# A change to a kernel

A Trainium2 kernel in raw Bass. Each change is traced through the code before it is run; then its result is given, and at the end why.

## The inputs

From the reference program:

~~~python
kernel_name = 'mk_xattn_ffn_d1_seqx_r4_d457e2'
~~~

The reference program's inputs, by name, type and shape:

~~~text
x: float32 [4, 512, 512]
ctx_1024: float32 [4, 512, 256]
L0_xattn_Wq: float32 [128, 256]
L0_xattn_bq: float32 [128]
L0_xattn_Wk: float32 [128, 256]
L0_xattn_bk: float32 [128]
L0_ffn_gate_w: float32 [8, 512]
L0_ffn_w_gate: float32 [8, 512, 352]
L0_ffn_w_up: float32 [8, 512, 352]
L0_ffn_w_down: float32 [8, 352, 512]
L0_ffn_sw_gate: float32 [512, 1408]
L0_ffn_sw_up: float32 [512, 1408]
L0_ffn_sw_down: float32 [1408, 512]
L0_ffn_shared_gate_w: float32 [512, 1]
~~~

## The kernel

This version passes the check below. Parts that the changes do not touch are left out, as marked.

~~~python
from contextlib import ExitStack
import concourse.bass as bass
from concourse import mybir
ALU = mybir.AluOpType
ACT = mybir.ActivationFunctionType
AX = mybir.AxisListType
F32 = mybir.dt.float32
F16 = mybir.dt.float16
BF16 = mybir.dt.bfloat16
P = 128
HI, LO = 0, 1
PAIRS = ((HI, HI), (HI, LO), (LO, HI))
# ... lines 13 to 26 stand in the diff
    (4, "gate"): [("x", 1)],
    (4, "up"): [("x", 2)],
    (4, "down"): [("x", 3)],
    (5, "gate"): [("attn", 0)],
    (5, "up"): [("attn", 1)],
    (5, "down"): [("attn", 2)],
    (6, "gate"): [("attn", 3)],
    (6, "up"): [("mix", 0)],
    (6, "down"): [("mix", 1)],
    (7, "gate"): [("mix", 2)],
    (7, "up"): [("mix", 3)],
    (7, "down"): [("stats2", 0)],
    (8, "start"): [("norm2", 0)],
    (8, "up"): [("h", 0)],
    (8, "down"): [("h", 1)],
    (9, "gate"): [("h", 2)],
# ... lines 43 to 49 stand in the diff
def build_xattn_moe(nc, x, ctx_in, w_q, b_q, w_k, b_k, gate_w, w_gate, w_up, w_down,
                    sw_gate, sw_up, sw_down, shared_gate_w, out, combine_dram):
    B, S, H = x.shape
    C = ctx_in.shape[2]
    E, _, I = w_gate.shape
    IS = sw_gate.shape[1]
    D = w_q.shape[0]
    RT = S // P
    KC = H // P
    CC = C // P
    EG = IS // I
    NG = E // EG + 1
    UT = IS // P
    NL = E + 1
    NC = NG * EG
    assert D == P and S == H and EG * I == IS and UT * P == IS and E % EG == 0
    EPS = 1e-5
    ATT_SCALE = 1024.0
    TURNS = CC + 3 * KC
    pieces = []
    for j in range(UT):
# ... lines 71 to 82 left out
    with ExitStack() as stack:
        def sb(name, shape, dt):
            return stack.enter_context(nc.sbuf_tensor(name, shape, dt))
        def sem(name):
            return stack.enter_context(nc.semaphore(name))
        bank = [stack.enter_context(nc.psum_tensor(f"bank{i}", [P, 512], F32)) for i in range(8)]
# ... lines 89 to 95 stand in the diff
        hT = sb("hT", [P, 2, KC, B * S], F16)
        weights = sb("weights", [P, UT, 2, 3, 512], BF16)
        staging = sb("staging", [P, 2, 3, 512], F32)
        ctx_sb = sb("ctx_sb", [P, RT, C], F32)
        normed = sb("normed", [P, RT, H], F32)
        xnT = sb("xnT", [P, 2, KC, S], F16)
        expo = sb("expo", [P, RT, S], F32)
        combineT = sb("combineT", [NC, S], F32)
        attn_space = sb("attn_space", [P, 2 * RT * S], F16)
        attnT = attn_space[:, :].rearrange("p (a t n) -> p a t n", a=2, t=RT)
# ... lines 106 to 113 left out
        wqk = sb("wqk", [P, 2, C], F32)
        wqkT = sb("wqkT", [P, 2, CC, P], F32)
        bqk = sb("bqk", [P, 2], F32)
        gw_rows = combineT[0:NL, :]
        gw_rest = sb("gw_rest", [P, 2, KC, NL], F32)
        gw3 = sb("gw3", [P, KC, 3, NL], BF16)
        ident = sb("ident", [P, P], F32)
        before = sb("before", [P, E, E], F32)
        minus_half = sb("minus_half", [P, RT], F32)
        stats = sb("stats", [P, 2, RT, 6], F32)
# ... lines 124 to 127 left out
        exp_sum = sb("exp_sum", [P, RT], F32)
        sum_scaled = sb("sum_scaled", [P, RT], F32)
        inv_sum = sb("inv_sum", [P, RT], F32)
        logits = sb("logits", [P, RT, NL], F32)
        top = sb("top", [P, RT], F32)
        exp_in = sb("exp_in", [P, RT, NL], F32)
        exp_out = sb("exp_out", [P, RT, NL], F32)
        soft_sum = sb("soft_sum", [P, RT], F32)
        soft_inv = sb("soft_inv", [P, RT], F32)
        probs = sb("probs", [P, RT, E], F32)
        compared = wqk[:, :, :].rearrange("p a (t e j) -> p a t e j", t=RT, e=E)
        greater, equal = compared[:, 0], compared[:, 1]
        rank = sb("rank", [P, RT, E], F32)
        top_sum = sb("top_sum", [P, RT], F32)
        top_inv = sb("top_inv", [P, RT], F32)
        gate_den = sb("gate_den", [P, RT], F32)
        gate_val = sb("gate_val", [P, RT], F32)
        combine = sb("combine", [P, RT, NC], F32)
# ... lines 146 to 152 stand in the diff
        consts_zeroed, consts_ready = sem("consts_zeroed"), sem("consts_ready")
        wqk_turned, wqkT_ready = sem("wqk_turned"), sem("wqkT_ready")
        gw_turned, gw_step = sem("gw_turned"), sem("gw_step")
        stats_done, aggr_done = [sem("stats_done1"), sem("stats_done2")], [sem("aggr_done1"), sem("aggr_done2")]
        var_ready, rstd_ready = [sem("var_ready1"), sem("var_ready2")], [sem("rstd_ready1"), sem("rstd_ready2")]
        normed_ready = [sem("normed_ready1"), sem("normed_ready2")]
        turned = sem("turned")
        ctxT_ready, qk_done, qk_ready = sem("ctxT_ready"), sem("qk_done"), sem("qk_ready")
        xhi_ready, xlo_ready = sem("xhi_ready"), sem("xlo_ready")
        energy_done, max_ready, exp_done = sem("energy_done"), sem("max_ready"), sem("exp_done")
        sum_ready, inv_ready = sem("sum_ready"), sem("inv_ready")
        attn_ready = sem("attn_ready")
        ahi_ready, alo_ready = sem("ahi_ready"), sem("alo_ready")
        mix_done, added = sem("mix_done"), sem("added")
        hhi_ready, hlo_ready = sem("hhi_ready"), sem("hlo_ready")
        logits_done, logits_read = sem("logits_done"), sem("logits_read")
        r_step, exp_in_ready, r_exp = sem("r_step"), sem("exp_in_ready"), sem("r_exp")
        combine_ready, combine_turned, combineT_ready = sem("combine_ready"), sem("combine_turned"), sem("combineT_ready")
        high_split, split = sem("high_split"), sem("split")
# ... lines 172 to 178 stand in the diff
        def turn_count(b, stage):
            return b * TURNS + {"ctx": 0, "x": CC, "attn": CC + KC, "h": CC + 2 * KC}[stage]
        block = stack.enter_context(nc.Block())
        @block.sync
        def _(sp):
            rows_t = rows[:, :].rearrange("p (t h) -> p t h", h=H)
# ... lines 185 to 198 stand in the diff
                    sp.wait_ge(split, n - 1)
                slot = n % 2
                if g < NG - 1:
                    for kind, w in ((GATE, w_gate), (UP, w_up)):
                        dst = staging[:, slot, kind, :].rearrange("p (k u) -> p k u", k=KC)
                        for p0, p1, e in pieces[j]:
                            u0 = j * P + p0 - e * I
                            src = w[g * EG + e, :, u0:u0 + p1 - p0].rearrange("(k p) u -> p k u", p=P)
                            sp.dma_start(dst[:, :, p0:p1], src).then_inc(staged[slot], 16)
                    src = w_down.rearrange("e i h -> (e i) h")[(g * UT + j) * P:(g * UT + j + 1) * P, :]
                else:
                    for kind, w in ((GATE, sw_gate), (UP, sw_up)):
                        sp.dma_start(staging[:, slot, kind, :].rearrange("p (k u) -> p k u", k=KC),
                                     w[:, j * P:(j + 1) * P].rearrange("(k p) u -> p k u", p=P)
                                     ).then_inc(staged[slot], 16)
                    src = sw_down[j * P:(j + 1) * P, :]
                sp.dma_start(staging[:, slot, DOWN, :], src).then_inc(staged[slot], 16)
            def load_group(g):
                for j in range(UT):
                    load_unit_tile(g, j)
            def share_combine(b):
                sp.wait_ge(combineT_ready, b + 1)
                sp.dma_start(combine_dram[:, b * S:(b + 1) * S], combineT[:, :]).then_inc(combine_stored, 16)
                sp.wait_ge(combine_stored, 16 * (b + 1))
            def load_combine(g, t):
                n = g * B + t
                if n:
# ... lines 226 to 232 stand in the diff
            for j in range(EARLY, UT):
                load_unit_tile(0, j)
            for t in range(1, B):
# ... lines 236 to 249 stand in the diff
            nc.gpsimd.memset(before[:, :, :], 1.0).then_inc(consts_zeroed, 1)
            nc.gpsimd.memset(minus_half[:, :], -0.5).then_inc(consts_ready, 1)
            pool.wait_ge(consts_zeroed, 2)
            nc.gpsimd.affine_select(out=ident[:, :], in_=ident[:, :], compare_op=ALU.not_equal, fill=1.0,
                                    base=0, pattern=[[-1, P]], channel_multiplier=1).then_inc(consts_ready, 1)
            nc.gpsimd.affine_select(out=before[:, :, :], in_=before[:, :, :], compare_op=ALU.is_gt, fill=0.0,
                                    base=0, pattern=[[1, E], [-1, E]], channel_multiplier=0).then_inc(consts_ready, 1)
            arrived = [0, 0]
            def split_unit_tile(g, j):
                slot = (g * UT + j) % 2
                n_dmas = 3 if g == NG - 1 else 1 + 2 * len(pieces[j])
# ... lines 261 to 267 stand in the diff
                                        ALU.subtract).then_inc(split, 1)
            def inverse_deviation(which, b):
                pool.wait_ge(var_ready[which], b + 1)
                nc.gpsimd.tensor_tensor(rstd[:, which, :], var_eps[:, which, :], minus_half[:, :],
# ... lines 272 to 281 stand in the diff
                split_unit_tile(0, j)
            inverse_deviation(1, 1)
            for b in range(2, B):
                inverse_deviation(0, b)
                inverse_deviation(1, b)
            for g in range(1, NG):
                for j in range(UT):
                    split_unit_tile(g, j)
        @block.scalar
        def _(act):
            def load_context(b):
                src = ctx_in[0] if isinstance(b, int) else ctx_in[bass.ds(b, 1)].rearrange("b s c -> (b s) c")
                act.dma_start(ctx_sb[:, :, :], src.rearrange("(t p) c -> p t c", p=P)).then_inc(ctx_loaded, 16)
            def context_turned(b, c):
                act.wait_ge(turned, turn_count(b, "ctx") + c + 1)
                nc.scalar.copy(ctxT[:, c, :], att_bank(b, "ctx", c)[:, :]).then_inc(ctxT_ready, 1)
            def project(b, i):
                act.wait_ge(qk_done, 2 * b + i + 1)
                nc.scalar.activation((qT, kT)[i], att_bank(b, "qk", i)[:, :], ACT.Identity,
                                     bias=bqk[:, i:i + 1]).then_inc(qk_ready, 1)
            def exponential(b, n):
                act.wait_ge(max_ready, RT * b + n + 1)
                nc.scalar.activation(expo[:, n, :], att_bank(b, "energy", n)[:, :], ACT.Exp,
                                     bias=neg_max[:, n:n + 1],
                                     accum_out=exp_sum[:, n:n + 1]).then_inc(exp_done, 1)
            def x_high(b, c):
                act.wait_ge(turned, turn_count(b, "x") + c + 1)
                nc.scalar.copy(xnT[:, HI, c, :], att_bank(b, "x", c)[:, :]).then_inc(xhi_ready, 1)
            def attn_high(b, c):
                act.wait_ge(turned, turn_count(b, "attn") + c + 1)
                nc.scalar.copy(attnT[:, HI, c, :], att_bank(b, "attn", c)[:, :]).then_inc(ahi_ready, 1)
            def h_high(b, c):
                act.wait_ge(turned, turn_count(b, "h") + c + 1)
                nc.scalar.copy(hT[:, HI, c, bass.ds(b * S, S)], att_bank(b, "h", c)[:, :]).then_inc(hhi_ready, 1)
            def router_exp(b):
                act.wait_ge(exp_in_ready, b + 1)
                nc.scalar.activation(exp_out[:, :, :], exp_in[:, :, :], ACT.Exp).then_inc(r_exp, 1)
            load_context(0)
# ... lines 320 to 334 stand in the diff
                h_high(0, c)
            router_exp(0)
            def attention(j, point, b):
                for stage, i in AT_POINT.get((j, point), ()):
                    if stage == "load":
                        load_context(b)
                    elif stage == "ctx":
                        context_turned(b, i)
                    elif stage == "qk":
                        project(b, i)
                    elif stage == "energy":
                        exponential(b, i)
                    elif stage == "x":
                        x_high(b, i)
                    elif stage == "attn":
                        attn_high(b, i)
                    elif stage == "h":
                        h_high(b, i)
                    elif stage == "logits":
                        router_exp(b)
            def ffn_block(n, b=None):
                def beside(j, point):
                    if b is not None:
                        attention(j, point, b)
                for j in range(UT):
                    beside(j, "start")
                    act.wait_ge(gate_done, n * UT + j + 1)
                    act.wait_ge(prod_ready, n * UT + PRIME + j)
                    nc.scalar.activation(silu_sb[:, :], gate_ps[:, :], ACT.Silu).then_inc(silu_ready, 1)
# ... lines 364 to 370 stand in the diff
                ffn_block(t, t + 1)
            with act.Fori(B - 1, NG * B) as n:
                ffn_block(n)
        @block.vector
        def _(dve):
            def statistics(which, b):
                if which == 1:
                    dve.wait_ge(added, RT * b + RT)
                    nc.vector.memset(carrier[:, 1:2], 0.0)
# ... lines 380 to 385 stand in the diff
                    op = nc.vector.bn_aggr(mean_var[:, which, i, :], stats[:, which, i, :])
                op.then_inc(aggr_done[which], 1)
                dve.wait_ge(aggr_done[which], b + 1)
                nc.vector.tensor_scalar(var_eps[:, which, :], mean_var[:, which, :, 1], EPS, None,
                                        ALU.add).then_inc(var_ready[which], 1)
            def normalize(which, b):
                dve.wait_ge(rstd_ready[which], b + 1)
# ... lines 393 to 399 stand in the diff
                                        ALU.subtract).then_inc(xlo_ready, 1)
            def row_max(b, n):
# ... lines 402 to 417 stand in the diff
                                        ALU.subtract).then_inc(alo_ready, 1)
            def add_mix(b, i):
                dve.wait_ge(mix_done, RT * b + i + 1)
                nc.vector.scalar_tensor_tensor(out=row_tile(b, i), in0=att_bank(b, "mix", i)[:, :],
                                               scalar=1.0 / ATT_SCALE, in1=row_tile(b, i),
                                               op0=ALU.mult, op1=ALU.add).then_inc(added, 1)
            def h_low(b, c):
                dve.wait_ge(hhi_ready, KC * b + c + 1)
                cols = bass.ds(b * S, S)
                nc.vector.tensor_tensor(hT[:, LO, c, cols], att_bank(b, "h", c)[:, :], hT[:, HI, c, cols],
                                        ALU.subtract).then_inc(hlo_ready, 1)
            def step(op, b, k):
                op.then_inc(r_step, 1)
                dve.wait_ge(r_step, ROUTE_STEPS * b + k)
            def over_tile(a):
                return a[:, :].unsqueeze(2).broadcast_to([P, RT, E])
            def read_logits(b):
                dve.wait_ge(logits_done, b + 1)
                parts = att_bank(b, "logits", 0)[:, 0:RT * 3 * NL].rearrange("p (t a e) -> p t e a", t=RT, a=3)
                nc.vector.tensor_reduce(logits[:, :, :], parts, AX.X, ALU.add).then_inc(logits_read, 1)
                dve.wait_ge(logits_read, b + 1)
                step(nc.vector.tensor_reduce(top[:, :], logits[:, :, 0:E], AX.X, ALU.max), b, 1)
                nc.vector.tensor_scalar(exp_in[:, :, E], logits[:, :, E], -1.0, None, ALU.mult)
                nc.vector.tensor_tensor(exp_in[:, :, 0:E], logits[:, :, 0:E], over_tile(top),
                                        ALU.subtract).then_inc(exp_in_ready, 1)
            def route(b):
                dve.wait_ge(r_exp, b + 1)
                nc.vector.tensor_scalar(gate_den[:, :], exp_out[:, :, E], 1.0, None, ALU.add)
                step(nc.vector.tensor_reduce(soft_sum[:, :], exp_out[:, :, 0:E], AX.X, ALU.add), b, 2)
                nc.vector.reciprocal(gate_val[:, :], gate_den[:, :])
                step(nc.vector.reciprocal(soft_inv[:, :], soft_sum[:, :]), b, 3)
# ... lines 449 to 460 stand in the diff
                                             .broadcast_to([P, RT, E * E]), ALU.mult), b, 6)
                step(nc.vector.tensor_tensor(greater.rearrange("p t e j -> p (t e j)"),
                                             greater.rearrange("p t e j -> p (t e j)"),
                                             equal.rearrange("p t e j -> p (t e j)"), ALU.add), b, 7)
                step(nc.vector.tensor_reduce(rank[:, :, :], greater, AX.X, ALU.add), b, 8)
                step(nc.vector.scalar_tensor_tensor(out=rank[:, :, :], in0=rank[:, :, :], scalar=TOP_K - 0.5,
                                                    in1=probs[:, :, :], op0=ALU.is_lt, op1=ALU.mult), b, 9)
                step(nc.vector.tensor_reduce(top_sum[:, :], rank[:, :, :], AX.X, ALU.add), b, 10)
                step(nc.vector.reciprocal(top_inv[:, :], top_sum[:, :]), b, 11)
                nc.vector.tensor_tensor(combine[:, :, 0:E], rank[:, :, :], over_tile(top_inv),
# ... lines 471 to 478 stand in the diff
            dve.sem_inc(down_done, PRIME)
            dve.sem_inc(block_summed, PRIME)
            dve.wait_ge(x0_loaded, 16)
            statistics(0, 0)
            normalize(0, 0)
            gw_ps = bank[3][:, 0:KC * NL].rearrange("p (k e) -> p k e", k=KC)
# ... lines 485 to 489 left out
            nc.vector.tensor_copy(gw3[:, :, 1, :], gw_rest[:, 0, :, :]).then_inc(gw_step, 1)
            dve.wait_ge(gw_step, 3)
            nc.vector.tensor_tensor(gw_rest[:, 1, :, :], gw_rest[:, 0, :, :], gw3[:, :, 1, :],
# ... lines 493 to 515 stand in the diff
                    if stage == "stats1":
                        statistics(0, b)
                    elif stage == "norm1":
                        normalize(0, b)
# ... lines 520 to 526 stand in the diff
                        attn_low(b, i)
                    elif stage == "mix":
                        add_mix(b, i)
                    elif stage == "stats2":
                        statistics(1, b)
                    elif stage == "norm2":
                        normalize(1, b)
                    elif stage == "h":
                        h_low(b, i)
                    elif stage == "logits":
# ... lines 537 to 544 stand in the diff
                        attention(j, point, b)
                for j in range(UT):
                    beside(j, "start")
                    beside(j, "gate")
                    dve.wait_ge(up_done, n * UT + j + 1)
                    dve.wait_ge(silu_ready, n * UT + PRIME + j + 1)
                    if j > 0:
                        dve.wait_ge(hid_lo, n * UT + j)
# ... lines 553 to 558 stand in the diff
                            op = nc.vector.tensor_tensor(prod[a:z, :], prod[a:z, :], combine_b[a:z, e, :], ALU.mult)
                    op.then_inc(scaled, 1)
                    beside(j, "up")
                    dve.wait_ge(hid_hi, n * UT + j + 1)
# ... lines 563 to 574 stand in the diff
        def _(pe):
            def turn_context(b, c):
                if c == 0:
                    pe.wait_ge(ctx_loaded, 16 * b + 16)
                if not isinstance(b, int):
                    pe.wait_ge((logits_read, combineT_ready)[c], b)
                for i in range(RT):
                    op = nc.tensor.transpose(att_bank(b, "ctx", c)[:, i * P:(i + 1) * P],
                                             ctx_sb[:, i, c * P:(c + 1) * P], ident[:, :])
                op.then_inc(turned, 1)
            def project(b, i):
                pe.wait_ge(ctxT_ready, CC * b + CC)
                for c in range(CC):
                    op = nc.tensor.matmul(att_bank(b, "qk", i)[:, :], wqkT[:, i, c, :], ctxT[:, c, :],
                                          start=(c == 0), stop=(c == CC - 1))
                op.then_inc(qk_done, 1)
            def energy(b, n):
                if n == 0:
                    pe.wait_ge(qk_ready, 2 * b + 2)
                elif n >= 2 and not isinstance(b, int):
                    pe.wait_ge(exp_done, RT * b + n - 1)
                nc.tensor.matmul(att_bank(b, "energy", n)[:, :], qT[:, n * P:(n + 1) * P], kT,
# ... lines 597 to 603 stand in the diff
                    else:
                        pe.wait_ge(xlo_ready, KC * b + c - 1)
                for i in range(RT):
                    op = nc.tensor.transpose(att_bank(b, "x", c)[:, i * P:(i + 1) * P],
                                             normed[:, i, c * P:(c + 1) * P], ident[:, :])
# ... lines 609 to 615 stand in the diff
                    else:
                        pe.wait_ge(alo_ready, KC * b + c - 1)
                for m in range(RT):
# ... lines 619 to 624 stand in the diff
                    pe.wait_ge(alo_ready, RT * b + RT)
# ... lines 626 to 639 stand in the diff
                    op = nc.tensor.transpose(att_bank(b, "h", c)[:, i * P:(i + 1) * P],
                                             normed[:, i, c * P:(c + 1) * P], ident[:, :])
                op.then_inc(turned, 1)
            def router_logits(b):
                pe.wait_ge(hlo_ready, KC * b + KC)
                for i in range(RT):
                    for c in range(KC):
                        for part in (HI, LO):
                            op = nc.tensor.matmul(att_bank(b, "logits", 0)[:, i * 3 * NL:(i + 1) * 3 * NL],
                                                  hT[:, part, c, bass.ds(b * S + i * P, P)],
                                                  gw3[:, c, :, :].rearrange("p a e -> p (a e)"),
                                                  start=(c == 0 and part == HI), stop=(c == KC - 1 and part == LO))
                op.then_inc(logits_done, 1)
            def turn_combine(b):
                pe.wait_ge(combine_ready, b + 1)
                for i in range(RT):
                    op = nc.tensor.transpose(att_bank(b, "combine", 0)[0:NC, i * P:(i + 1) * P],
# ... lines 657 to 663 stand in the diff
                                             wqk[:, i, c * P:(c + 1) * P], ident[:, :])
            op.then_inc(wqk_turned, 1)
            for c in range(CC):
                turn_context(0, c)
            pe.wait_ge(gw_loaded, 32)
            for c in range(KC):
                op = nc.tensor.transpose(bank[3][:, c * NL:(c + 1) * NL], gw_rows[:, c * P:(c + 1) * P],
                                         ident[0:NL, 0:NL])
# ... lines 672 to 691 stand in the diff
                        turn_context(b, i)
                    elif stage == "qk":
                        project(b, i)
                    elif stage == "energy":
                        energy(b, i)
                    elif stage == "x":
                        turn_x(b, i)
                    elif stage == "attn":
                        turn_attn(b, i)
                    elif stage == "mix":
                        mix(b, i)
                    elif stage == "h":
# ... lines 704 to 711 stand in the diff
                        for s, (wp, hp) in enumerate(PAIRS):
                            op = nc.tensor.matmul(ps[:, :], weights[:, j, wp, kind, c * P:(c + 1) * P],
                                                  hT[:, hp, c, bass.ds(t * S, S)], start=(c == 0 and s == 0),
                                                  stop=(c == KC - 1 and s == len(PAIRS) - 1))
                    return op
# ... lines 717 to 729 stand in the diff
                for j in range(UT):
                    pe.wait_ge(split, g * UT + j + 1)
                    pe.wait_ge(silu_ready, n * UT + PRIME + j)
                    product(GATE, j, gate_ps).then_inc(gate_done, 1)
# ... lines 734 to 739 stand in the diff
                    beside(j, "down")
                for j in range(UT - 2, UT):
# ... lines 742 to 747 stand in the diff
        "L0_ffn_w_gate", "L0_ffn_w_up", "L0_ffn_w_down", "L0_ffn_sw_gate", "L0_ffn_sw_up", "L0_ffn_sw_down",
        "L0_ffn_shared_gate_w"]
# ... lines 750 to 765 left out
~~~

## The check

Each version is built for the chip and then run in the instruction-level simulator with its race detector on. The run must end, and the outputs must be finite and agree with the reference within bounds. A version can fail by a data race, a semaphore race, a deadlock, NaN or inf, wrong values, a read of memory that it has not written, or a refusal by the build. The simulator fills memory that was never written with NaN and refuses most reads of bytes that still belong to an earlier tile.

## Change 1, to the kernel above

~~~diff
--- before.py
+++ after.py
@@ -13,14 +13,14 @@
 TOP_K = 2
 EARLY = 5
 AT_POINT = {
-    (0, "start"): [("load", 0), ("stats1", 0)],
+    (0, "start"): [("load", 0)],
     (0, "up"): [("ctx", 0)],
+    (0, "down"): [("stats1", 0)],
     (1, "gate"): [("ctx", 1)],
     (1, "up"): [("qk", 0)],
-    (1, "down"): [("norm1", 0)],
     (2, "gate"): [("qk", 1)],
     (2, "up"): [("energy", 0)],
-    (2, "down"): [("energy", 1)],
+    (2, "down"): [("energy", 1), ("norm1", 0)],
     (3, "gate"): [("energy", 2)],
     (3, "up"): [("energy", 3)],
     (3, "down"): [("x", 0), ("scale", 0)],
@@ -43,7 +43,6 @@
     (9, "up"): [("h", 3)],
     (9, "down"): [("logits", 0)],
     (10, "gate"): [("route", 0)],
-    (10, "down"): [("combine", 0)],
 }
 ROUTE_STEPS = 11
 GATE, UP, DOWN = 0, 1, 2
@@ -89,7 +88,7 @@
         gate_ps, up_ps, out_ps = bank[2], bank[3], bank[4:8]
         def att_bank(b, stage, i):
             if isinstance(b, int) and b == 0:
-                first = {"ctx": 0, "qk": 2, "energy": 4, "x": 0, "attn": 4, "mix": 0, "h": 4, "logits": 0, "combine": 1}
+                first = {"ctx": 0, "qk": 6, "energy": 4, "x": 0, "attn": 4, "mix": 0, "h": 4, "logits": 0, "combine": 1}
                 return bank[first[stage] + i]
             return bank[1] if stage == "combine" else bank[i % 2]
         rows = sb("rows", [P, B * RT * H], F32)
@@ -146,7 +145,7 @@
         carrier = sb("carrier", [P, 2], F32)
         x0_loaded, x_rest_loaded = sem("x0_loaded"), sem("x_rest_loaded")
         ctx_loaded = sem("ctx_loaded")
-        wqk_loaded, gw_loaded = sem("wqk_loaded"), sem("gw_loaded")
+        wqk_loaded, bqk_loaded, gw_loaded = sem("wqk_loaded"), sem("bqk_loaded"), sem("gw_loaded")
         staged = [sem("staged0"), sem("staged1")]
         combine_stored = sem("combine_stored")
         combine_loaded, out_stored = sem("combine_loaded"), sem("out_stored")
@@ -172,7 +171,7 @@
         gate_done, up_done, down_done = sem("gate_done"), sem("up_done"), sem("down_done")
         silu_ready, prod_ready = sem("silu_ready"), sem("prod_ready")
         scaled, hid_hi, hid_lo = sem("scaled"), sem("hid_hi"), sem("hid_lo")
-        block_summed = sem("block_summed")
+        out_done, block_summed = sem("out_done"), sem("block_summed")
         PRIME = 1
         def row_tile(b, i):
             return rows[:, bass.ds((b * RT + i) * H, H)]
@@ -185,14 +184,6 @@
             def load_rows(b0, b1, x_sem):
                 sp.dma_start(rows_t[:, b0 * RT:b1 * RT, :],
                              x[b0:b1].rearrange("b (t p) h -> p (b t) h", p=P)).then_inc(x_sem, 16)
-            load_rows(0, 1, x0_loaded)
-            sp.dma_start(wqk[:, 0, :], w_q).then_inc(wqk_loaded, 16)
-            sp.dma_start(wqk[:, 1, :], w_k).then_inc(wqk_loaded, 16)
-            sp.dma_start(bqk[:, 0:1], b_q.rearrange("(p a) -> p a", a=1)).then_inc(wqk_loaded, 16)
-            sp.dma_start(bqk[:, 1:2], b_k.rearrange("(p a) -> p a", a=1)).then_inc(wqk_loaded, 16)
-            sp.dma_start(gw_rows[0:E, :], gate_w).then_inc(gw_loaded, 16)
-            sp.dma_start(gw_rows[E:NL, :], shared_gate_w.rearrange("h a -> a h")).then_inc(gw_loaded, 16)
-            load_rows(1, B, x_rest_loaded)
             def load_unit_tile(g, j):
                 n = g * UT + j
                 if n >= 2:
@@ -226,7 +217,17 @@
                     sp.wait_ge(scaled, UT * n)
                 src = combine_dram[g * EG:(g + 1) * EG, t * S:(t + 1) * S]
                 sp.dma_start(combine_b[:, :, :], src.partition_broadcast(P)).then_inc(combine_loaded, 16)
-            for j in range(EARLY):
+            sp.dma_start(wqk[:, 0, :], w_q).then_inc(wqk_loaded, 16)
+            sp.dma_start(wqk[:, 1, :], w_k).then_inc(wqk_loaded, 16)
+            load_rows(0, 1, x0_loaded)
+            sp.dma_start(bqk[:, 0:1], b_q.rearrange("(p a) -> p a", a=1)).then_inc(bqk_loaded, 16)
+            sp.dma_start(bqk[:, 1:2], b_k.rearrange("(p a) -> p a", a=1)).then_inc(bqk_loaded, 16)
+            sp.dma_start(gw_rows[0:E, :], gate_w).then_inc(gw_loaded, 16)
+            sp.dma_start(gw_rows[E:NL, :], shared_gate_w.rearrange("h a -> a h")).then_inc(gw_loaded, 16)
+            load_unit_tile(0, 0)
+            load_unit_tile(0, 1)
+            load_rows(1, B, x_rest_loaded)
+            for j in range(2, EARLY):
                 load_unit_tile(0, j)
             share_combine(0)
             load_combine(0, 0)
@@ -236,14 +237,18 @@
                 share_combine(t)
                 load_combine(0, t)
             for g in range(1, NG):
-                load_group(g)
-                for t in range(B):
+                for j in range(UT - 2):
+                    load_unit_tile(g, j)
+                load_combine(g, 0)
+                for j in range(UT - 2, UT):
+                    load_unit_tile(g, j)
+                for t in range(1, B):
                     load_combine(g, t)
             for t in range(B):
-                sp.wait_ge(block_summed, PRIME + B * (NG - 1) + t + 1)
-                sp.dma_start(out[t].rearrange("(t p) h -> p t h", p=P),
-                             rows_t[:, t * RT:(t + 1) * RT, :]).then_inc(out_stored, 16)
-            sp.wait_ge(out_stored, 16 * B)
+                for i in range(RT):
+                    sp.wait_ge(block_summed, PRIME + RT * (B * (NG - 1) + t) + i + 1)
+                    sp.dma_start(out[t, i * P:(i + 1) * P, :], row_tile(t, i)).then_inc(out_stored, 16)
+            sp.wait_ge(out_stored, 16 * B * RT)
         @block.gpsimd
         def _(pool):
             nc.gpsimd.memset(ident[:, :], 0.0).then_inc(consts_zeroed, 1)
@@ -261,7 +266,10 @@
                 arrived[slot] += 16 * n_dmas
                 pool.wait_ge(staged[slot], arrived[slot])
                 if g > 0:
-                    pool.wait_ge(down_done, PRIME + UT * (B * g - 1) + j + 1)
+                    if j < UT - 1:
+                        pool.wait_ge(down_done, PRIME + (UT - 1) * (B * g - 1) + j + 1)
+                    else:
+                        pool.wait_ge(block_summed, PRIME + RT * B * g)
                 nc.gpsimd.tensor_copy(weights[:, j, HI, :, :], staging[:, slot, :, :]).then_inc(high_split, 1)
                 pool.wait_ge(high_split, g * UT + j + 1)
                 nc.gpsimd.tensor_tensor(weights[:, j, LO, :, :], staging[:, slot, :, :], weights[:, j, HI, :, :],
@@ -272,10 +280,10 @@
                                         ALU.pow).then_inc(rstd_ready[which], 1)
             pool.wait_ge(consts_ready, 3)
             inverse_deviation(0, 0)
-            for j in range(0, 2):
+            for j in range(0, 3):
                 split_unit_tile(0, j)
             inverse_deviation(1, 0)
-            for j in range(2, EARLY):
+            for j in range(3, EARLY):
                 split_unit_tile(0, j)
             inverse_deviation(0, 1)
             for j in range(EARLY, UT):
@@ -320,15 +328,15 @@
             act.wait_ge(wqk_turned, 1)
             nc.scalar.copy(wqkT[:, :, :, :].rearrange("p a c d -> p (a c d)"),
                            bank[2][:, :]).then_inc(wqkT_ready, 1)
-            act.wait_ge(wqk_loaded, 64)
             for c in range(CC):
                 context_turned(0, c)
+            act.wait_ge(bqk_loaded, 32)
             for i in range(2):
                 project(0, i)
+            for c in range(KC):
+                x_high(0, c)
             for n in range(RT):
                 exponential(0, n)
-            for c in range(KC):
-                x_high(0, c)
             for c in range(KC):
                 attn_high(0, c)
             for c in range(KC):
@@ -364,7 +372,7 @@
                     beside(j, "gate")
                     beside(j, "up")
                     act.wait_ge(scaled, n * UT + j + 1)
-                    act.wait_ge(down_done, n * UT + PRIME + max(0, j - 2))
+                    act.wait_ge(down_done, n * (UT - 1) + PRIME + max(0, j - 2))
                     nc.scalar.copy(hidden[:, j % 3, HI, :], prod[:, :]).then_inc(hid_hi, 1)
                     beside(j, "down")
             with act.Fori(0, B - 1) as t:
@@ -380,6 +388,8 @@
                 for i in range(RT):
                     op = nc.vector.bn_stats(stats[:, which, i, :], row_tile(b, i))
                 op.then_inc(stats_done[which], 1)
+                variance(which, b)
+            def variance(which, b):
                 dve.wait_ge(stats_done[which], b + 1)
                 nc.vector.memset(carrier[:, 0:1], 0.0)
                 for i in range(RT):
@@ -393,7 +403,7 @@
                 for i in range(RT):
                     op = nc.vector.tensor_scalar(normed[:, i, :], row_tile(b, i), mean_var[:, which, i, 0:1],
                                                  rstd[:, which, i:i + 1], ALU.subtract, ALU.mult)
-                op.then_inc(normed_ready[which], 1)
+                    op.then_inc(normed_ready[which], 1)
             def x_low(b, c):
                 dve.wait_ge(xhi_ready, KC * b + c + 1)
                 nc.vector.tensor_tensor(xnT[:, LO, c, :], att_bank(b, "x", c)[:, :], xnT[:, HI, c, :],
@@ -402,16 +412,16 @@
                 dve.wait_ge(energy_done, RT * b + n + 1)
                 nc.vector.tensor_reduce(neg_max[:, n:n + 1], att_bank(b, "energy", n)[:, :], AX.X, ALU.max,
                                         negate=True).then_inc(max_ready, 1)
-            def scale_attn(b):
-                dve.wait_ge(exp_done, RT * b + RT)
-                nc.vector.tensor_scalar(sum_scaled[:, :], exp_sum[:, :], 1.0 / ATT_SCALE, None,
+            def scale_attn(b, n):
+                one = slice(n, n + 1)
+                dve.wait_ge(exp_done, RT * b + n + 1)
+                nc.vector.tensor_scalar(sum_scaled[:, one], exp_sum[:, one], 1.0 / ATT_SCALE, None,
                                         ALU.mult).then_inc(sum_ready, 1)
-                dve.wait_ge(sum_ready, b + 1)
-                nc.vector.reciprocal(inv_sum[:, :], sum_scaled[:, :]).then_inc(inv_ready, 1)
-                dve.wait_ge(inv_ready, b + 1)
-                for n in range(RT):
-                    op = nc.vector.tensor_scalar(expo[:, n, :], expo[:, n, :], inv_sum[:, n:n + 1], None, ALU.mult)
-                op.then_inc(attn_ready, 1)
+                dve.wait_ge(sum_ready, RT * b + n + 1)
+                nc.vector.reciprocal(inv_sum[:, one], sum_scaled[:, one]).then_inc(inv_ready, 1)
+                dve.wait_ge(inv_ready, RT * b + n + 1)
+                nc.vector.tensor_scalar(expo[:, n, :], expo[:, n, :], inv_sum[:, one], None,
+                                        ALU.mult).then_inc(attn_ready, 1)
             def attn_low(b, c):
                 dve.wait_ge(ahi_ready, KC * b + c + 1)
                 nc.vector.tensor_tensor(attnT[:, LO, c, :], att_bank(b, "attn", c)[:, :], attnT[:, HI, c, :],
@@ -449,12 +459,10 @@
                 nc.vector.tensor_copy(combine[:, :, E:NC],
                                       gate_val[:, :].unsqueeze(2).broadcast_to([P, RT, NC - E]))
                 step(nc.vector.tensor_tensor(probs[:, :, :], exp_out[:, :, 0:E], over_tile(soft_inv), ALU.mult), b, 4)
-                for i in range(RT):
-                    p_other = probs[:, i, :].unsqueeze(1).broadcast_to([P, E, E])
-                    p_own = probs[:, i, :].unsqueeze(2).broadcast_to([P, E, E])
-                    nc.vector.tensor_tensor(greater[:, i, :, :], p_other, p_own, ALU.is_gt)
-                    op = nc.vector.tensor_tensor(equal[:, i, :, :], p_other, p_own, ALU.is_equal)
-                step(op, b, 5)
+                p_other = probs[:, :, :].unsqueeze(2).broadcast_to([P, RT, E, E])
+                p_own = probs[:, :, :].unsqueeze(3).broadcast_to([P, RT, E, E])
+                nc.vector.tensor_tensor(greater, p_other, p_own, ALU.is_gt)
+                step(nc.vector.tensor_tensor(equal, p_other, p_own, ALU.is_equal), b, 5)
                 step(nc.vector.tensor_tensor(equal.rearrange("p t e j -> p t (e j)"),
                                              equal.rearrange("p t e j -> p t (e j)"),
                                              before[:, :, :].rearrange("p e j -> p (e j)").unsqueeze(1)
@@ -471,8 +479,6 @@
                                         ALU.mult).then_inc(combine_ready, 1)
             def combine_out(b):
                 dve.wait_ge(combine_turned, b + 1)
-                if not isinstance(b, int):
-                    dve.wait_ge(combine_stored, 16 * b)
                 nc.vector.tensor_copy(combineT[:, :], att_bank(b, "combine", 0)[0:NC, :]).then_inc(combineT_ready, 1)
             dve.sem_inc(silu_ready, PRIME)
             dve.sem_inc(prod_ready, PRIME)
@@ -493,23 +499,28 @@
                                     ALU.subtract).then_inc(gw_step, 1)
             dve.wait_ge(gw_step, 4)
             nc.vector.tensor_copy(gw3[:, :, 2, :], gw_rest[:, 1, :, :]).then_inc(gw_step, 1)
+            x_low(0, 0)
             for n in range(RT):
+                if n + 1 < KC:
+                    x_low(0, n + 1)
                 row_max(0, n)
-            scale_attn(0)
-            for c in range(KC):
-                x_low(0, c)
+                if n > 0:
+                    scale_attn(0, n - 1)
+            scale_attn(0, RT - 1)
             for c in range(KC):
                 attn_low(0, c)
             for i in range(RT):
                 add_mix(0, i)
-            statistics(1, 0)
+                dve.wait_ge(added, i + 1)
+                op = nc.vector.bn_stats(stats[:, 1, i, :], row_tile(0, i))
+            op.then_inc(stats_done[1], 1)
+            variance(1, 0)
             normalize(1, 0)
             for c in range(KC):
                 h_low(0, c)
             dve.wait_ge(consts_ready, 3)
             read_logits(0)
             route(0)
-            combine_out(0)
             dve.wait_ge(x_rest_loaded, 16)
             def attention(j, point, b):
                 for stage, i in AT_POINT.get((j, point), ()):
@@ -520,7 +531,8 @@
                     elif stage == "energy":
                         row_max(b, i)
                     elif stage == "scale":
-                        scale_attn(b)
+                        for n in range(RT):
+                            scale_attn(b, n)
                     elif stage == "x":
                         x_low(b, i)
                     elif stage == "attn":
@@ -537,8 +549,6 @@
                         read_logits(b)
                     elif stage == "route":
                         route(b)
-                    elif stage == "combine":
-                        combine_out(b)
             def ffn_block(n, t, b=None):
                 def beside(j, point):
                     if b is not None:
@@ -553,6 +563,8 @@
                     nc.vector.tensor_tensor(prod[:, :], silu_sb[:, :], up_ps[:, :], ALU.mult).then_inc(prod_ready, 1)
                     dve.wait_ge(prod_ready, n * UT + PRIME + j + 1)
                     if j == 0:
+                        if b is not None:
+                            combine_out(b - 1)
                         dve.wait_ge(combine_loaded, n * 16 + 16)
                     for p0, p1, e in pieces[j]:
                         for a, z in legal(p0, p1):
@@ -563,12 +575,13 @@
                     nc.vector.tensor_tensor(hidden[:, j % 3, LO, :], prod[:, :], hidden[:, j % 3, HI, :],
                                             ALU.subtract).then_inc(hid_lo, 1)
                     beside(j, "down")
-                dve.wait_ge(down_done, n * UT + PRIME + UT)
-                for i in range(RT):
-                    op = nc.vector.tensor_tensor(row_tile(t, i), out_ps[i][:, :], row_tile(t, i), ALU.add)
-                op.then_inc(block_summed, 1)
+                for i in range(RT):
+                    dve.wait_ge(out_done, n * RT + i + 1)
+                    nc.vector.tensor_tensor(row_tile(t, i), out_ps[i][:, :], row_tile(t, i),
+                                            ALU.add).then_inc(block_summed, 1)
             with dve.Fori(0, B - 1) as t:
                 ffn_block(t, t, t + 1)
+            combine_out(B - 1)
             with dve.Fori(B - 1, NG * B) as n:
                 ffn_block(n, n % B)
         @block.tensor
@@ -597,7 +610,7 @@
                                  start=True, stop=True).then_inc(energy_done, 1)
             def turn_x(b, c):
                 if c == 0:
-                    pe.wait_ge(normed_ready[0], b + 1)
+                    pe.wait_ge(normed_ready[0], RT * b + RT)
                 if not isinstance(b, int):
                     if c < 2:
                         pe.wait_ge(exp_done, RT * b + c + 3)
@@ -609,7 +622,7 @@
                 op.then_inc(turned, 1)
             def turn_attn(b, c):
                 if c == 0:
-                    pe.wait_ge(attn_ready, b + 1)
+                    pe.wait_ge(attn_ready, RT * b + RT)
                 if not isinstance(b, int):
                     if c < 2:
                         pe.wait_ge(xlo_ready, KC * b + c + 3)
@@ -619,6 +632,12 @@
                     op = nc.tensor.transpose(att_bank(b, "attn", c)[:, m * P:(m + 1) * P],
                                              expo[:, m, c * P:(c + 1) * P], ident[:, :])
                 op.then_inc(turned, 1)
+            def mix_chunk(b, i, c):
+                for s, (xp, ap) in enumerate(PAIRS):
+                    op = nc.tensor.matmul(att_bank(b, "mix", i)[:, :], xnT[:, xp, c, i * P:(i + 1) * P],
+                                          attnT[:, ap, c, :], start=(c == 0 and s == 0),
+                                          stop=(c == KC - 1 and s == len(PAIRS) - 1))
+                return op
             def mix(b, i):
                 if i == 0:
                     pe.wait_ge(xlo_ready, KC * b + KC)
@@ -626,14 +645,11 @@
                 elif i >= 2 and not isinstance(b, int):
                     pe.wait_ge(added, RT * b + i - 1)
                 for c in range(KC):
-                    for s, (xp, ap) in enumerate(PAIRS):
-                        op = nc.tensor.matmul(att_bank(b, "mix", i)[:, :], xnT[:, xp, c, i * P:(i + 1) * P],
-                                              attnT[:, ap, c, :], start=(c == 0 and s == 0),
-                                              stop=(c == KC - 1 and s == len(PAIRS) - 1))
+                    op = mix_chunk(b, i, c)
                 op.then_inc(mix_done, 1)
             def turn_h(b, c):
                 if c == 0:
-                    pe.wait_ge(normed_ready[1], b + 1)
+                    pe.wait_ge(normed_ready[1], RT * b + RT)
                 elif c >= 2 and not isinstance(b, int):
                     pe.wait_ge(hlo_ready, KC * b + c - 1)
                 for i in range(RT):
@@ -657,7 +673,7 @@
                                              combine[:, i, :], ident[:, :])
                 op.then_inc(combine_turned, 1)
             pe.wait_ge(consts_ready, 3)
-            pe.wait_ge(wqk_loaded, 64)
+            pe.wait_ge(wqk_loaded, 32)
             for i in range(2):
                 for c in range(CC):
                     op = nc.tensor.transpose(bank[2][:, (i * CC + c) * P:(i * CC + c + 1) * P],
@@ -672,20 +688,32 @@
             op.then_inc(gw_turned, 1)
             pe.wait_ge(wqkT_ready, 1)
             project(0, 0)
+            project(0, 1)
             pe.wait_ge(gw_step, 5)
-            project(0, 1)
+            for c in range(KC):
+                turn_x(0, c)
             for n in range(RT):
                 energy(0, n)
             for c in range(KC):
-                turn_x(0, c)
-            for c in range(KC):
                 turn_attn(0, c)
+            pe.wait_ge(xlo_ready, KC)
+            for c in range(KC // 2):
+                pe.wait_ge(alo_ready, c + 1)
+                for i in range(RT):
+                    mix_chunk(0, i, c)
+            pe.wait_ge(alo_ready, KC)
             for i in range(RT):
-                mix(0, i)
-            for c in range(KC):
-                turn_h(0, c)
+                for c in range(KC // 2, KC):
+                    op = mix_chunk(0, i, c)
+                op.then_inc(mix_done, 1)
+            for i in range(RT):
+                pe.wait_ge(normed_ready[1], i + 1)
+                for c in range(KC):
+                    op = nc.tensor.transpose(att_bank(0, "h", c)[:, i * P:(i + 1) * P],
+                                             normed[:, i, c * P:(c + 1) * P], ident[:, :])
+                    if i == RT - 1:
+                        op.then_inc(turned, 1)
             router_logits(0)
-            turn_combine(0)
             def attention(j, point, b):
                 for stage, i in AT_POINT.get((j, point), ()):
                     if stage == "ctx":
@@ -704,8 +732,6 @@
                         turn_h(b, i)
                     elif stage == "logits":
                         router_logits(b)
-                    elif stage == "combine":
-                        turn_combine(b)
             def ffn_block(n, g, t, b=None):
                 def product(kind, j, ps):
                     for c in range(KC):
@@ -717,13 +743,16 @@
                 def down(j):
                     pe.wait_ge(hid_lo, n * UT + j + 1)
                     if j == 0:
-                        pe.wait_ge(block_summed, n + PRIME)
+                        pe.wait_ge(block_summed, n * RT + PRIME)
                     for i in range(RT):
                         for s, (hp, wp) in enumerate(PAIRS):
                             op = nc.tensor.matmul(out_ps[i][:, :], hidden[:, j % 3, hp, i * P:(i + 1) * P],
                                                   weights[:, j, wp, DOWN, :], start=(j == 0 and s == 0),
                                                   stop=(j == UT - 1 and s == len(PAIRS) - 1))
-                    op.then_inc(down_done, 1)
+                        if j == UT - 1:
+                            op.then_inc(out_done, 1)
+                    if j < UT - 1:
+                        op.then_inc(down_done, 1)
                 def beside(j, point):
                     if b is not None:
                         attention(j, point, b)
@@ -734,6 +763,8 @@
                     beside(j, "gate")
                     pe.wait_ge(prod_ready, n * UT + PRIME + j)
                     product(UP, j, up_ps).then_inc(up_done, 1)
+                    if j == 0 and b is not None:
+                        turn_combine(b - 1)
                     beside(j, "up")
                     if j >= 2:
                         down(j - 2)
@@ -742,6 +773,7 @@
                     down(j)
             with pe.Fori(0, B - 1) as t:
                 ffn_block(t, 0, t, t + 1)
+            turn_combine(B - 1)
             with pe.Fori(B - 1, NG * B) as n:
                 ffn_block(n, n // B, n % B)
 _INS = ["x", "ctx_1024", "L0_xattn_Wq", "L0_xattn_bq", "L0_xattn_Wk", "L0_xattn_bk", "L0_ffn_gate_w",
~~~

### Trace

1. Hunks in order.
- AT_POINT: stats1 goes to (0,down), norm1 to (2,down); the combine point is removed.
- att_bank: b=0 "qk" goes from banks 2-3 to 6-7.
- Semaphores: bqk_loaded and out_done are added.
- SP: load order changes. x0 comes after w_q/w_k, x_rest after unit tile 1, load_combine(g,0) before the last two tiles. Output goes out per row tile.
- Pool: down_done counts by UT-1; the last tile waits on block_summed; 3 tiles are split before inverse_deviation(1,0).
- ACT: waits on bqk_loaded, runs x_high before the exponentials, new down_done count.
- DVE: variance is split off, normed_ready per tile, scale_attn per n, 4-D compares, combine_out moved without its combine_stored wait, prologue reordered, sums per bank.
- PE: matching waits, mix_chunk, prologue reordered, out_done, turn_combine moved.

2. Sizes. RT=KC=4 from the 512-column banks and S == H. `bank[2][:, :]` holds 2*CC*128 columns, so CC=2 and C=256; `compared` gives RT*E*E=256, so E=8. UT is at least 11 from AT_POINT.

3. Prologue loads. wqk_loaded receives 2 DMAs =32 and PE waits 32. bqk_loaded receives 32 and ACT waits 32 before `project`, the reader of bqk. Both waits are for the full total, so no partial completion passes. Tiles 0 and 1 need no split; tile 2 waits for split 1, which Pool reaches once var_ready[0] is 1, and that needs only x0. No cycle here.

4. Do banks 6-7 for qk clash? Before `project(0,0)` nothing used them. energy(0,0) waits qk_ready 2, so ACT has read 6 and 7 before energy 2 and 3 write them.

5. turn_x(0,c) writes banks 0-3 before energy. Banks 0,1: ctxT_ready CC was waited in `project`. Bank 2: wqkT_ready 1. Bank 3: `pe.wait_ge(gw_step, 5)`, whose last increment follows DVE's gw_ps reads. normed_ready[0] is 4 after normalize(0,0), which DVE runs before the gw work. The turned order stays ctx, x, attn, h, so turn_count holds.

6. Is there a prologue cycle between ACT and DVE? ACT runs x_high 0..3, then exponential 0..3. DVE runs x_low 0, x_low 1, row_max 0, x_low 2, row_max 1, scale 0, and so on. x_high needs only turned; exponential 0 needs max_ready 1; scale 0 needs exp_done 1. Every wait points back. scale_attn(b,n): exp_done, sum_ready, inv_ready at RT*b+n+1, one increment each per n, for b=0 and in the loop alike. attn_ready reaches RT*b+RT, PE's wait. The definitions of qT, kT and ctxT are left out; the early x_low and x_high write only xnT, and whether those names share bytes with xnT is not shown.

7. Prologue mix. After xlo_ready 4, c=0 waits alo_ready 1 and c=1 waits 2; each chunk reads attnT[:, :, c] only. The start flag falls at c=0,s=0 once per bank. A first_mm clears its own 2 KiB bank, and the four open groups sit in banks 0-3 separately. DVE meanwhile reads attn banks 4-7. mix_done reaches i+1 after chunks 2,3 of each i. DVE adds, waits added i+1, then runs bn_stats: a same-engine read after write with its wait. stats_done[1]=1, and variance(1,0) waits 1.

8. Prologue h: i outer, c inner, banks 4..7; turned rises once per c at i=3, behind all earlier transposes of that bank. PE had waited alo_ready 4, so the attn banks are free. Each i waits normed_ready[1] i+1. The loop waits RT*b+RT are consistent with 4 increments per normalize.

9. Route compares. `p_other` is [P,4,8,8] with steps (8,0,1), `p_own` with (8,1,0): other varies along j and own along e, as in the old per-i form. Is that too many dims? The Trainium skill (DVE scalar operands page) gives tensor_tensor three 3-D patterns, and its SBUF page keeps the partition count outside the step/count pairs. Three free dims fit.

10. combine moved. Block 0 (b=1): PE after product UP 0 waits combine_ready 1 (route(0)) and transposes into bank 1. Its last user was mix 1, read before normed_ready[1]; in later blocks it is h 3, covered by hlo_ready in router_logits. DVE copies and combineT_ready becomes 1. turn_context(1,1) at (1,gate) waits combineT_ready 1 before writing bank 1; turn_context(1,0) uses bank 0 behind logits_read 1. After the loop PE runs turn_combine(B-1), DVE combine_out(B-1): counts B and B.

11. The removed `dve.wait_ge(combine_stored, 16 * b)`: does combineT get overwritten under the DMA that stores it? Before combine_out(t), DVE in block t-1 waited combine_loaded 16*t. SP issues that load only after `sp.wait_ge(combine_stored, 16 * (b + 1))` with b=t-1, which is 16t. So the store of t-1 completes first. For t=0, the gw_rows bytes were read before gw_turned; DVE's own wait is in left-out lines, but PE's turn_combine follows gw_step 5 and DVE waits combine_turned. `combine` itself: route(b) rewrites it at j=10, after DVE passed combine_turned b.

12. Could SP deadlock on share_combine(0)? It follows tiles 0..4, whose last two splits need var_ready[1], a prologue value. DVE's combine_out(0) needs up_done 1, needing split 1. Then Pool's inverse_deviation(0,1) waits stats1 at (0,down), reachable once combine_loaded is 16; splits 5.. follow. norm1 at (2,down) needs only that rstd. For t=1 block 1 j=0 gives combineT_ready 2, then scaled UT is already met. Good.

13. down_done now counts UT-1 per block. With UT=11: block n, j=3 needs down(0) done: n*10+1+1, matched. For j=0..2, the previous block's down(10) reads slot 1 and is uncounted. ACT's copy also waits scaled n*11+j+1, which DVE raises only after its previous block's four out_done waits, and the last one follows down(10). The reuse is ordered. Pool: g=1, j=0 waits 1+10*(B-1)+1; j=10 waits block_summed 1+4B, after every matmul of block B-1.

14. Sums. PE raises out_done after bank i's last matmul; DVE waits n*4+i+1 and reads bank 4+i while PE writes a later bank. down(0) of block n waits block_summed n*4+1, all earlier sums plus PRIME. Output waits 1+4*(B*(NG-1)+t)+i+1 precede out rows i*128..+128, matching "(t p)". The final wait 16*B*4 equals the DMAs issued.

15. load_combine(g,0) before tiles UT-2, UT-1: it waits scaled UT*B*g, produced by group g-1 blocks whose weights and combine loads were already issued. Block B*g then gets its tiles; no cycle. combine_b has no reader left at that count.

16. Weighing: no step left a fault. The riskiest access is combine_out writing combineT without its old wait, closed by `sp.wait_ge(combine_stored, 16 * (b + 1))` ahead of the combine load that DVE awaits. Next is the hidden slot of down(UT-1), closed by the out_done waits before the next block's scaled. Remaining doubt lies in the left-out aliases. The forecast is a pass.

Verdict before the run: it passes the check (chance of passing: 88 in 100).

### Result

The version passed the check.

## Why change 1 passed

A near version failed with a data race:

~~~text
PsumBankConflict: PSUM bank conflict (core 0): PE WRITE(bank1) and the earlier DVE READ(bank1) both use PSUM bank 1, partitions 0-31, and nothing orders them: the earlier instruction is DVE instruction #38 and engine PE is only synchronized with DVE instructions through #37.
Prior Instruction I-925 : DVE TensorTensor wait:S[xhi_ready]>=2 out=[dt.float16@xnT_set+2560:[[4096, 128], [1, 512]]] in=[dt.float32@bank1_set:[[512, 128], [1, 512]], dt.float16@xnT_set+512:[[4096, 128], [1, 512]]] op=AluOpType.subtract  update:S[xlo_ready]++1
[cut]
~~~

From that version to this one:

~~~diff
--- before.py
+++ after.py
@@ -89,5 +89,5 @@
         def att_bank(b, stage, i):
             if isinstance(b, int) and b == 0:
-                first = {"ctx": 0, "qk": 2, "energy": 4, "x": 0, "attn": 4, "mix": 0, "h": 4, "logits": 0, "combine": 1}
+                first = {"ctx": 0, "qk": 6, "energy": 4, "x": 0, "attn": 4, "mix": 0, "h": 4, "logits": 0, "combine": 1}
                 return bank[first[stage] + i]
             return bank[1] if stage == "combine" else bank[i % 2]
@@ -334,8 +334,8 @@
             for i in range(2):
                 project(0, i)
+            for c in range(KC):
+                x_high(0, c)
             for n in range(RT):
                 exponential(0, n)
-            for c in range(KC):
-                x_high(0, c)
             for c in range(KC):
                 attn_high(0, c)
@@ -500,5 +500,8 @@
             dve.wait_ge(gw_step, 4)
             nc.vector.tensor_copy(gw3[:, :, 2, :], gw_rest[:, 1, :, :]).then_inc(gw_step, 1)
+            x_low(0, 0)
             for n in range(RT):
+                if n + 1 < KC:
+                    x_low(0, n + 1)
                 row_max(0, n)
                 if n > 0:
@@ -506,5 +509,4 @@
             scale_attn(0, RT - 1)
             for c in range(KC):
-                x_low(0, c)
                 attn_low(0, c)
             for i in range(RT):
@@ -687,14 +689,14 @@
             pe.wait_ge(wqkT_ready, 1)
             project(0, 0)
+            project(0, 1)
             pe.wait_ge(gw_step, 5)
-            project(0, 1)
+            for c in range(KC):
+                turn_x(0, c)
             for n in range(RT):
                 energy(0, n)
             for c in range(KC):
-                turn_x(0, c)
-            for c in range(KC):
                 turn_attn(0, c)
+            pe.wait_ge(xlo_ready, KC)
             for c in range(KC // 2):
-                pe.wait_ge(xlo_ready, c + 1)
                 pe.wait_ge(alo_ready, c + 1)
                 for i in range(RT):
~~~

The easiest place to break is the prologue mix. It runs chunk by chunk, so `for i in range(RT): mix_chunk(0, i, c)` writes banks 0-3 already at c=0. The same banks hold the turned x, because "x": 0 and "mix": 0 share a first bank, and `x_low(0, c)` reads bank c on DVE.

The near version waited only `pe.wait_ge(xlo_ready, c + 1)` and `pe.wait_ge(alo_ready, c + 1)`, with DVE alternating x_low and attn_low. After the waits of c=0, PE had seen xlo_ready 1 and alo_ready 1. The matmuls of i=1 in that same pass then wrote bank 1 while x_low(0, 1) could still be reading it. The message names that reader: I-925, a subtract waiting `S[xhi_ready]>=2` and reading bank1_set, DVE #38, with PE synchronized only through #37. The PE writer is not printed in full; it is likely the matmul of `mix_chunk(0, 1, 0)`.

Here `pe.wait_ge(xlo_ready, KC)` stands before the first chunk, so all four reads have completed. All x_low calls also precede attn_low on DVE, so alo_ready 1 comes after them too. The kernel before the change waited for all KC in `mix`.

The rule comes from the message and from the Trainium skill's PSUM page: engines must be ordered by bank and quadrant.

On a chip. No chip run of this version is shown, and a pass in the simulator leaves that open.

The trace in hindsight. The forecast was right. Step 7 decided it, with "After xlo_ready 4, c=0 waits alo_ready 1". It had the ordering wait, but closed the bank question through zero regions and the attn banks, and never set the x_low reads of banks 0-3 against the writes of all four mix banks. Step 16 ranked combineT first instead. Step 6 left a doubt on aliases of qT, kT and ctxT, and step 11 leaned partly on left-out gw lines; the pass settles both for the simulator only.

To carry over. When an accumulation is reordered so that one chunk writes several PSUM banks, check that the wait before the first chunk covers the earlier readers of every one of those banks, and not only the operand of that chunk.
